# A change to a kernel

A Trainium2 kernel in raw Bass. Each change is traced through the code before it is run; then its result is given, and at the end why.

## The inputs

The reference program's inputs, by name, type and shape:

~~~text
x: float32 [12500, 64]
src: int32 [200000]
dst: int32 [200000]
edge_attr_16: float32 [200000, 16]
edge_attr_64: float32 [200000, 64]
edge_weight1: float32 [200000, 1]
node_vec1: float32 [12500, 1]
L0_gnn_Wq: float32 [64, 64]
L0_gnn_bq: float32 [64]
L0_gnn_W_src: float32 [64, 64]
L0_gnn_b_src: float32 [64]
L0_gnn_W_dst: float32 [64, 64]
L0_gnn_W_fc1: float32 [64, 64]
L0_gnn_b_fc1: float32 [64]
L0_gnn_W_fc2: float32 [64, 64]
L0_gnn_b_fc2: float32 [64]
L0_gnn_W_fc3: float32 [64, 64]
L0_gnn_b_fc3: float32 [64]
L0_gnn_W_kv: float32 [64, 128]
L0_gnn_b_kv: float32 [128]
L0_gnn_W_proj: float32 [64, 64]
L0_gnn_b_proj: float32 [64]
L1_gnn_W: float32 [64, 64]
L1_gnn_b: float32 [64]
L2_gnn_weight1: float32 [64, 64]
L2_gnn_weight2: float32 [64, 64]
L3_gnn_W: float32 [64, 64]
L3_gnn_a: float32 [144, 1]
~~~

## The kernel

This version passes the check below. Parts that the changes do not touch are left out, as marked.

~~~python
import concourse.bass as bass
from concourse import mybir
from contextlib import ExitStack
I32 = mybir.dt.int32
F32 = mybir.dt.float32
BF16 = mybir.dt.bfloat16
ALU = mybir.AluOpType
ACT = mybir.ActivationFunctionType
AX = mybir.AxisListType
DVE_ONLY = (mybir.EngineType.DVE,)
POOL_ONLY = (mybir.EngineType.Pool,)
PE_ONLY = (mybir.EngineType.PE,)
P = 128
C = 64
HEADS = 4
REC = 68
# ... lines 17 to 21 left out
G = 4
RING = 4
# ... lines 24 to 47 left out
def bcast(ap, axis, shape):
    return ap.unsqueeze(axis).to_broadcast(shape)
def constants(nc, sb, sem, K):
    K.ident = sb("ident", [P, P], F32)
    K.identb = sb("identb", [P, P], BF16)
    K.iota = sb("iota", [P, P], F32)
    K.iota4 = sb("iota4", [P, P, SLOTS], BF16)
    K.ident128b = sb("ident128b", [P, P], BF16)
    K.ones = sb("ones", [P, P], F32)
    K.iotac = sb("iotac", [P, 1], F32)
    K.zero = sb("zero", [P, P], BF16)
    s_zero, s_made = sem("const_zeroed"), sem("const_made")
    with nc.Block() as block:
        @block.gpsimd
        def _(pool):
# ... lines 63 to 66 left out
            nc.gpsimd.memset(K.zero[:, :], 0.0).then_inc(s_made, 1)
# ... lines 68 to 78 left out
def sort_edges(nc, sem, counts, D, K, dram, A, Al, krow, KB, fills, fills32):
# ... lines 80 to 84 left out
    with ExitStack() as ctx:
# ... lines 86 to 109 left out
        rows = sb("rows", [P, 3], F32)
# ... lines 111 to 121 left out
        earlier = sb("earlier", [P, 2, P], F32)
# ... lines 123 to 234 left out
        with ExitStack() as pctx:
            hps = [pctx.enter_context(nc.psum_tensor(f"hps{k}", [P, 2, P], F32)) for k in range(2)]
            tps = pctx.enter_context(nc.psum_tensor("tps", [P, 3], F32))
            bps = pctx.enter_context(nc.psum_tensor("bps", [P, 512], F32))
            dps = pctx.enter_context(nc.psum_tensor("dps", [P, 2, P], F32))
            nps = pctx.enter_context(nc.psum_tensor("nps", [P, P], F32))
            kps = [pctx.enter_context(nc.psum_tensor(f"kps{u}", [P, P], F32)) for u in range(2)]
            with nc.Block() as block:
                @block.sync
                def _(sp):
# ... lines 245 to 250 left out
                    sp.dma_start(A[0:A_rows, :].rearrange("(p n t) c -> p n (t c)", p=P, t=16),
                                 bcast(patA[:, :, :].rearrange("p t c -> p (t c)"), 1, [P, NT // 16, 16 * REC])).then_inc(s_fill, 16)
                    for out, pat, w, most in ((Al[0:Al_rows, :], patB[:, :, :].rearrange("p r c -> p (r c)"), NGC * SLOTS * 4, 4 * 272),
                                              (KB[0:D.NCH, :], patK[:, :], NGC * SLOTS, 2 * 272)):
                        piece = largest_piece(w, most)
                        sp.dma_start(out.rearrange("(p n) c -> p (n c)", p=P).rearrange("p (m w) -> p m w", w=piece),
                                     bcast(pat[:, 0:piece], 1, [P, w // piece, piece])).then_inc(s_fill, 16)
# ... lines 258 to 261 left out
                def _(act):
# ... lines 263 to 268 left out
                    for pat, given in ((patY, fills), (patZ, fills32)):
                        for out, n, w in given:
                            nc.scalar.dma_start(out.rearrange("p (m q) c -> p m (q c)", q=4), bcast(pat[:, 0:4 * w], 1, [P, n // 4, 4 * w])).then_inc(s_fill2, 16)
                @block.vector
                def _(dve):
                    dve.sem_inc(s_h, 2)
                    with dve.Fori(0, NG // 2) as i:
                        for u in range(2):
# ... lines 277 to 280 left out
                            nc.vector.tensor_tensor(
                                onehot[:, u, HI, :, 0:NB, :], bcast(K.iota4[:, 0:NB, 0:2], 1, [P, 2 * PAIRS, NB, 2]),
                                bcast(keys(HI), 2, [P, 2 * PAIRS, NB, 2]), ALU.is_equal)
                            nc.vector.tensor_tensor(
                                onehot[:, u, LO, :, :, :], bcast(K.iota4[:, :, 0:2], 1, [P, 2 * PAIRS, P, 2]),
                                bcast(keys(LO), 2, [P, 2 * PAIRS, P, 2]), ALU.is_equal).then_inc(s_oh, 1)
                @block.tensor
                def _(pe):
                    zero = K.zero
# ... lines 290 to 293 left out
                    nc.tensor.matmul(hps[0][:, :, :], zero[:, :], bcast(zero[:, :], 1, [P, 2, P]), start=True, stop=False)
                    nc.tensor.matmul(hps[1][:, 0, :], zero[:, :], zero[:, :], start=True, stop=False)
# ... lines 296 to 305 left out
                    nc.tensor.matmul(hps[0][:, :, :], zero[:, :], bcast(zero[:, :], 1, [P, 2, P]), start=False, stop=True)
                    nc.tensor.matmul(hps[1][:, 0, :], zero[:, :], zero[:, :], start=False, stop=True).then_inc(s_h, 1)
# ... lines 308 to 313 left out
            with nc.Block() as block:
                @block.vector
                def _(dve):
# ... lines 317 to 339 left out
                    for part in range(3):
                        step(dve, nc.vector.tensor_copy(K.dl3[:, :, part], dlf[:, :]))
                        if part < 2:
                            step(dve, nc.vector.tensor_tensor(dlf[:, :], dlf[:, :], K.dl3[:, :, part], ALU.subtract))
# ... lines 344 to 389 left out
        s_xt, s_xc, s_m1, s_h1, s_m2, s_h2, s_m3 = (sem("attr_turned"), sem("attr_copied"), sem("fc1_done"), sem("silu1_done"),
                                                    sem("fc2_done"), sem("silu2_done"), sem("fc3_done"))
# ... lines 392 to 394 left out
        with nc.Block() as block:
            @block.sync
            def _(sp):
                def loads(i, rows_hi, after=None):
                    for u in range(2):
                        g = i * 2 + u
                        if after is not None:
# ... lines 402 to 406 left out
                        if after is not None:
# ... lines 408 to 412 left out
                        if after is not None:
# ... lines 414 to 435 left out
            def onehots(g, u, part):
                k, h, half = parts[part]
                first = k * PAIRS + half * (PAIRS // 2)
                nc.vector.tensor_tensor(
                    onehot[:, u, h, first:first + PAIRS // 2, :, :], bcast(K.iota4[:, :, 0:2], 1, [P, PAIRS // 2, P, 2]),
                    bcast(hilo[:, bass.ds(g, 1), h, k, half * (SG // 2):(half + 1) * (SG // 2)].rearrange("p o (q t) -> p (o q) t", t=2), 2,
                          [P, PAIRS // 2, P, 2]), ALU.is_equal).then_inc(s_one, 1)
            @block.vector
            def _(dve):
                def weights(g, u):
                    v = 1 - u
                    dve.wait_ge(s_m3, g + 1)
                    nc.vector.tensor_tensor(rec[:, v, :, 0:C], xps[v][:, :].rearrange("p (t c) -> p t c", c=C),
                                            bcast(w1[:, bass.ds(g * SG, SG)], 2, [P, SG, C]), ALU.mult).then_inc(s_rec, 1)
# ... lines 450 to 457 left out
                for part in range(NK):
                    onehots(0, 0, part)
                counted(-1, -1)
                with dve.Fori(0, NG // 2) as i:
                    for u in range(2):
                        g = i * 2 + u
                        dve.wait_ge(s_ea[u], (i + 1) * 64)
                        nc.vector.tensor_tensor(prod16[:, :, :], ea16[:, u, :, :], bcast(a16[:, :], 1, [P, SG, 16]), ALU.mult).then_inc(s_p16, 1)
                        dve.wait_ge(s_rb[u], (i + 1) * 32)
                        dve.wait_ge(s_kc, g + 1)
                        for c in range(PAIRS):
# ... lines 469 to 489 left out
                            for part in (2 * c, 2 * c + 1):
                                if part < NK:
                                    onehots(g + 1, 1 - u, part)
# ... lines 493 to 537 left out
            def _(pe):
# ... lines 539 to 548 left out
                nc.tensor.matmul(xps[1][:, :], K.zero[:, :], bcast(K.zero[:, :], 1, [P, 4, P]), start=True, stop=True).then_inc(s_m3, 1)
# ... lines 550 to 607 left out
def skewed(eng, n, stages, enter=None):
    first = max(a for a, _ in stages)
    lastly = -min(min(a for a, _ in stages), 0)
    def step(i, u, low, high):
        for ahead, run in stages:
            q = u + ahead
            if low is not None and q < low or high is not None and q >= high:
# ... lines 615 to 618 left out
    def body(i, last):
        if enter is not None:
# ... lines 621 to 628 left out
        self.sem = s
# ... lines 630 to 648 left out
def wait(eng, s, value):
    if isinstance(value, int) and value <= 0:
        return
    if isinstance(s, Count):
        eng.wait_ge(s.sem, value + s.base)
    else:
        eng.wait_ge(s, value)
def loop(eng, n, body):
    body(0, n == 1)
    if n > 2:
        with eng.Fori(1, n - 1) as i:
# ... lines 660 to 665 stand in the diff
    rows = kin + 1 if bias else kin
    with ExitStack() as ctx:
        fed = ctx.enter_context(nc.sbuf_tensor(f"{name}_fed", [P, 2, 4, kin], F32))
        fedT = ctx.enter_context(nc.sbuf_tensor(f"{name}_fedT", [P, 2, 4 * P], F32))
        stage = ctx.enter_context(nc.sbuf_tensor(f"{name}_stage", [P, 2, 4, tw], F32))
        turned = [ctx.enter_context(nc.psum_tensor(f"{name}_turned{u}", [P, 4 * P], F32)) for u in range(2)]
        prod = [[ctx.enter_context(nc.psum_tensor(f"{name}_prod{u}{c}", [P, 4, w], F32)) for c, w in enumerate(widths)]
                for u in range(2)]
        s_fed, s_turn, s_copy, s_mm, s_ev = (counts.get("node_fed"), counts.get("node_turned"), counts.get("node_copied"),
# ... lines 675 to 677 left out
        with nc.Block() as block:
            @block.gpsimd
            def _(pool):
                nc.gpsimd.memset(stage[:, :, :, :], 0.0).then_inc(s_one.sem, 1)
                if carrier is not None:
                    carrier.carry(pool, carried)
            @block.vector
            def _(dve):
# ... lines 686 to 694 left out
                def body(i, last):
                    for u in range(2):
                        g = i * 2 + u
                        wait(dve, s_mm, g + 1)
                        if table is not None:
                            wait(dve, s_tab[u], i * 16)
                        evict(dve, g, [prod[u][c][:, :, :] for c in range(len(widths))], stage[:, u, :, :]).then_inc(s_ev.sem, 1)
# ... lines 702 to 715 left out
            def _(pe):
                def body(i, last):
                    for u in range(2):
# ... lines 719 to 726 left out
                        wait(pe, s_ev, g - 1)
# ... lines 728 to 735 left out
            if table is not None:
                @block.sync
                def _(sp):
                    view = table.rearrange("(g j p) c -> p g j c", j=4, p=P)
                    def body(i, last):
                        for u in range(2):
                            g = i * 2 + u
                            wait(sp, s_ev, g + 1)
# ... lines 744 to 747 left out
        finished(*[(s, 2 * n) for s in (s_fed, s_turn, s_copy, s_mm, s_ev)], (s_one, 2 if bias else 1),
                 *[(s, 16 * n) for s in s_tab if table is not None])
def layer_norm(nc, counts, D, K, name, out=None):
    NB = D.NB
    with ExitStack() as ctx:
# ... lines 753 to 758 left out
        with nc.Block() as block:
            @block.vector
            def _(dve):
# ... lines 762 to 764 left out
                nc.vector.tensor_tensor(K.x[:, :, :], K.x[:, :, :], bcast(m[:, :], 2, [P, NB, C]), ALU.subtract).then_inc(s_c.sem, 1)
# ... lines 766 to 770 left out
                nc.vector.tensor_tensor(K.x[:, :, :], K.x[:, :, :], bcast(v[:, :], 2, [P, NB, C]), ALU.mult).then_inc(s_x.sem, 1)
# ... lines 772 to 777 left out
            if out is not None:
# ... lines 779 to 794 left out
def score_edges(nc, sem, counts, D, K, A, tabS, tabD, wkv, al, V):
    NT = D.NT
    n = NT // BODY
    with ExitStack() as ctx:
        def sb(nm, s, d=F32):
            return ctx.enter_context(nc.sbuf_tensor(nm, s, d))
        def ps(nm, s, d=F32):
            return ctx.enter_context(nc.psum_tensor(nm, s, d))
        rec = sb("sc_rec", [P, RING, G, REC])
        idx = sb("sc_idx", [P, RING, G], I32)
        rows = sb("sc_rows", [P, RING, G, C])
        oh = sb("sc_oh", [P, 2, G, P], BF16)
# ... lines 807 to 823 left out
        with nc.Block() as block:
# ... lines 825 to 875 left out
            def _(pe):
                pe.wait_ge(s_one, 1)
                held = {}
                def turn_onehot(i, u):
# ... lines 880 to 882 left out
                    for j in range(G):
                        m = nc.tensor.transpose(ot[:, j, :], oh[:, u % 2, j, :], K.identb[:, :])
# ... lines 885 to 916 left out
            def _(dve):
                def prep(i, u):
# ... lines 919 to 924 left out
                    nc.vector.tensor_tensor(oh[:, u % 2, :, :], bcast(K.iota[:, :], 1, [P, G, P]),
                                            bcast(K.kl[0][:, bass.ds(g * G, G)], 2, [P, G, P]), ALU.is_equal).then_inc(s_oh, 1)
# ... lines 927 to 950 left out
def segment_softmax(nc, counts, D, K, name, X, heads, k, carrier):
# ... lines 952 to 954 left out
    with ExitStack() as ctx:
# ... lines 956 to 971 left out
        tps = [ctx.enter_context(nc.psum_tensor(f"{name}_t{u}", [P, P], F32)) for u in range(deep)]
        rps = [ctx.enter_context(nc.psum_tensor(f"{name}_r{u}", [1, 2, 2, P], F32)) for u in range(2)]
        cps = [ctx.enter_context(nc.psum_tensor(f"{name}_c{u}", [P, 2], F32)) for u in range(2)]
# ... lines 975 to 1003 left out
        with nc.Block() as block:
# ... lines 1005 to 1008 left out
            def _(sp):
                for n, (h, c, w) in enumerate(sends):
                    wait(sp, s_c, n + 1)
                    to = kd[1:NSLOT + 1] if h is None else sd[h]
# ... lines 1013 to 1022 left out
            def _(pe):
# ... lines 1024 to 1042 left out
                for n, (h, c, w) in enumerate(sends):
                    wait(pe, s_c, n - deep + 1)
                    src = keyT[:, c:c + w] if h is None else X[:, c:c + w, h]
# ... lines 1046 to 1125 left out
def weighted_sum(nc, counts, D, K, name, k, V, X, heads, acc, carrier):
# ... lines 1127 to 1129 left out
    with ExitStack() as ctx:
        rows = ctx.enter_context(nc.sbuf_tensor(f"{name}_rows", [P, RING, G, C], F32))
        msg = ctx.enter_context(nc.sbuf_tensor(f"{name}_msg", [P, RING, G, REC], F32))
        oh = ctx.enter_context(nc.sbuf_tensor(f"{name}_oh", [P, RING, G, P], F32))
        other = ctx.enter_context(nc.sbuf_tensor(f"{name}_other", [P, D.NB, width], F32))
        sums = ctx.enter_context(nc.sbuf_tensor(f"{name}_sums", [P, half, G, width], F32))
        part = [ctx.enter_context(nc.psum_tensor(f"{name}_part{u}", [P, G, P], F32)) for u in range(RING)]
        s_sum = counts.get("weigh_sums_copied")
        s_oh, s_mm, s_z, s_ex, s_one = (counts.get(f"weigh_{x}") for x in ("messages", "products", "zeroed", "extras", "onehots"))
        s_acc = [counts.get("weigh_added"), counts.get("weigh_other_added")]
        s_ld = [counts.get(f"weigh_loaded{u}") for u in range(RING)]
        vv = V.rearrange("(g p j) c -> p g j c", j=G, p=P)
        def add(on, eng, y, i, u, blocks):
            if u // half != y:
                return
            for j in range(G):
# ... lines 1146 to 1150 left out
                wait(eng, s_acc[y], done)
                b = blocks[(u - y * half) * G + j]
                to = (acc, other)[y]
                new = part[u][:, j:j + 1, 0:width] if y == 0 else sums[:, u - half, j:j + 1, :]
                on.tensor_tensor(to[:, bass.ds(b, 1), 0:width], to[:, bass.ds(b, 1), 0:width], new, ALU.add).then_inc(s_acc[y].sem, 1)
# ... lines 1156 to 1158 left out
        with nc.Block() as block:
            @block.gpsimd
            def _(pool):
                held = {}
                nc.gpsimd.memset(acc[:, :, :], 0.0).then_inc(s_z.sem, 1)
# ... lines 1164 to 1181 left out
            def _(pe):
                def body(i, last_):
                    for u in range(RING):
# ... lines 1185 to 1188 left out
                        if u < half:
                            wait(pe, s_acc[0], ((i - 1) * half + u + 1) * G)
                        else:
                            wait(pe, s_sum, (i - 1) * half + u - half + 1)
                        for j in range(G):
                            m = nc.tensor.matmul(part[u][:, j, 0:width], oh[:, u, j, :], msg[:, u, j, 0:width], start=True, stop=True)
# ... lines 1195 to 1197 left out
            def _(dve):
                held = {}
                wait(dve, s_z, 2)
                def onehots(i, u):
                    g = i * RING + u
                    wait(dve, s_mm, g - RING + 1)
                    nc.vector.tensor_tensor(oh[:, u, :, :], bcast(K.iota[:, :], 1, [P, G, P]),
                                            bcast(K.kl[k][:, bass.ds(g * G, G)], 2, [P, G, P]), ALU.is_equal).then_inc(s_one.sem, 1)
# ... lines 1206 to 1216 left out
                for y in range(2):
                    wait(dve, s_acc[y], D.NT // 2)
                nc.vector.tensor_tensor(acc[:, :, 0:width], acc[:, :, 0:width], other[:, :, :], ALU.add)
            @block.scalar
            def _(act):
# ... lines 1222 to 1225 left out
                def copy_sums(i, u):
                    if u >= half:
                        wait(act, s_mm, i * RING + u + 1)
                        wait(act, s_acc[1], ((i - 1) * half + u - half + 1) * G)
                        nc.scalar.copy(sums[:, u - half, :, :], part[u][:, :, 0:width]).then_inc(s_sum.sem, 1)
                skewed(act, n, [(2, extras), (0, copy_sums)])
        finished(*[(s, RING * n) for s in (s_oh, s_mm, s_ex, s_one)], *[(s, D.NT // 2) for s in s_acc], (s_z, 2), (s_sum, half * n),
                 *[(s, 16 * n) for s in s_ld])
def read_cells(nc, sem, D, K, Al, kbD, beside_pool, beside_act):
# ... lines 1235 to 1237 left out
    with ExitStack() as ctx:
# ... lines 1239 to 1245 left out
        rowsb = sb("rows", [P, 2, P], BF16)
# ... lines 1247 to 1252 left out
        tps = [ctx.enter_context(nc.psum_tensor(f"rc_t{u}", [P, P], F32)) for u in range(2)]
        lps = [ctx.enter_context(nc.psum_tensor(f"rc_l{u}", [P, BODY, 4], F32)) for u in range(RING)]
# ... lines 1255 to 1275 left out
        with nc.Block() as block:
# ... lines 1277 to 1289 left out
            def _(dve):
                step = stepper(dve, s_v)
                dve.wait_ge(s_ld, 16)
                nc.vector.tensor_tensor(K.keyA[:, :, :], raw[:, :, :, 0], bcast(K.cfirst[:, :], 2, [P, NG, SLOTS]), ALU.subtract)
# ... lines 1294 to 1354 left out
        self.nc, self.D, self.K, self.KB = nc, D, K, KB
# ... lines 1356 to 1366 left out
def turn_keys(nc, sem, D, K, KB, carrier):
# ... lines 1368 to 1372 left out
    with ExitStack() as ctx:
        rows = ctx.enter_context(nc.sbuf_tensor("tk_rows", [P, deep, P], BF16))
        tps = [ctx.enter_context(nc.psum_tensor(f"tk_t{u}", [P, P], BF16)) for u in range(deep)]
# ... lines 1376 to 1404 left out
    return bass.AP(tensor=at.tensor, offset=at.offset + g * (SLOTS * P), ap=[[0, P], [1, SLOTS * P]])
def expand_rows(nc, counts, D, K, name, t3, toA, toB):
    W = 3 * C
    n = D.NG // RING
    lists = [q for q in ((0, K.krA, toA), (1, K.krB, toB)) if q[2] is not None]
    with ExitStack() as ctx:
        def sb(nm, s, d):
            return ctx.enter_context(nc.sbuf_tensor(f"{name}_{nm}", s, d))
        keys = {k: sb(f"keys{k}", [P, RING, SLOTS * P], BF16) for k, _, _ in lists}
        oh = {k: sb(f"oh{k}", [P, 2, SLOTS * P], BF16) for k, _, _ in lists}
# ... lines 1415 to 1420 stand in the diff
        s_ev = {k: counts.get(f"expand_evicted{k}") for k, _, _ in lists}
        s_out = {k: [counts.get(f"expand_stored{k}{u}", k == 0) for u in range(RING)] for k, _, _ in lists}
        with nc.Block() as block:
            @block.sync
            def _(sp):
                def load(i, u):
                    g = i * RING + u
                    for k, kr, _ in lists:
# ... lines 1429 to 1431 left out
                def store(i, u):
                    g = i * RING + u
                    if toB is not None:
                        wait(sp, s_ev[1], g + 1)
# ... lines 1436 to 1438 left out
                for k, _, _ in lists:
# ... lines 1440 to 1442 left out
            def _(pool):
                if toA is not None:
                    for g in range(D.NG):
                        u = g % RING
                        wait(pool, s_ev[0], g + 1)
# ... lines 1448 to 1451 left out
            def _(dve):
                def turn(i, u):
                    g = i * RING + u
                    for k, _, _ in lists:
                        wait(dve, s_key[k][u], (i + 1) * 16)
                        wait(dve, s_mm[k], g - 1)
                        nc.vector.tensor_scalar(oh[k][:, u % 2, :], keys[k][:, u, :], K.iotac[:, :], None, ALU.is_equal).then_inc(s_oh[k].sem, 1)
                def evict(i, u):
                    g = i * RING + u
                    if toA is not None:
                        wait(dve, s_mm[0], g + 1)
                        wait(dve, s_out[0][u], i * 16)
                        nc.vector.tensor_copy(stage[0][:, u, 0:2, :], rows[0][u % 2][0][:, :, 0:W])
                        nc.vector.tensor_copy(stage[0][:, u, 2:4, :], rows[0][u % 2][1][:, :, 0:W]).then_inc(s_ev[0].sem, 1)
                skewed(dve, n, [(2, turn), (0, evict)])
            @block.scalar
            def _(act):
                def evict(i, u):
                    g = i * RING + u
                    if toB is not None:
                        wait(act, s_mm[1], g + 1)
                        wait(act, s_out[1][u], i * 16)
                        nc.scalar.copy(stage[1][:, u, 0:2, :], rows[1][u % 2][0][:, :, 0:W])
                        nc.scalar.copy(stage[1][:, u, 2:4, :], rows[1][u % 2][1][:, :, 0:W]).then_inc(s_ev[1].sem, 1)
                skewed(act, n, [(0, evict)])
            @block.tensor
            def _(pe):
                held = {}
# ... lines 1480 to 1495 stand in the diff
def sum_rows(nc, counts, D, K, name, acc, fromB, fromA):
    W = 3 * C
    n = D.NG // RING
    lists = [q for q in ((0, K.keyA, fromB), (1, K.keyB, fromA)) if q[2] is not None]
    with ExitStack() as ctx:
        def sb(nm, s, d):
# ... lines 1502 to 1508 stand in the diff
        s_acc = counts.get("sum_added")
        L = len(lists)
        with nc.Block() as block:
            @block.sync
            def _(sp):
                if fromA is not None:
                    def load(i, u):
# ... lines 1516 to 1521 left out
            def _(pool):
                if fromB is not None:
# ... lines 1524 to 1529 left out
            def _(dve):
                held = {}
                def onehots(i, u):
                    g = i * RING + u
                    for k, keys, _ in lists:
                        wait(dve, s_mm[k], g - 1)
                        nc.vector.tensor_tensor(oh[k][:, u % 2, :, :], K.iota4[:, :, :],
                                                bcast(keys[:, bass.ds(g, 1), :].rearrange("p o r -> p (o r)"), 1, [P, P, SLOTS]),
                                                ALU.is_equal).then_inc(s_oh[k].sem, 1)
                def add(i, u):
                    g = i * RING + u
                    for q, (k, _, _) in enumerate(lists):
# ... lines 1542 to 1548 stand in the diff
                                                                           min_val=0, max_val=D.blocks - 1, skip_runtime_bounds_check_because=CLAMPED)[1]
                skewed(dve, n, [(1, onehots), (0, add)], blocks)
            @block.tensor
            def _(pe):
# ... lines 1553 to 1565 stand in the diff
        finished((s_acc, L * D.NG))
def attention_rows(nc, counts, D, K, name, t3, YB, XB, dn):
    W = C + 2
    n = D.NG // RING
    with ExitStack() as ctx:
        def sb(nm, s, d=F32):
            return ctx.enter_context(nc.sbuf_tensor(f"{name}_{nm}", s, d))
        keys = [sb(f"keys{k}", [P, RING, SLOTS * P], BF16) for k in range(2)]
# ... lines 1574 to 1579 stand in the diff
        s_ev = [counts.get(f"expand_evicted{k}") for k in range(2)]
        s_out = [[counts.get(f"expand_stored{k}{u}", k == 0) for u in range(RING)] for k in range(2)]
        s_one = counts.get("expand_ones")
        view = XB[0:D.NCH, :].rearrange("(g p) c -> p g c", p=P)
        with nc.Block() as block:
            @block.sync
            def _(sp):
# ... lines 1587 to 1592 left out
                def store(i, u):
                    g = i * RING + u
                    wait(sp, s_ev[1], g + 1)
# ... lines 1596 to 1602 left out
            def _(pool):
# ... lines 1604 to 1606 left out
                for g in range(D.NG):
                    u = g % RING
                    wait(pool, s_ev[0], g + 1)
# ... lines 1610 to 1613 left out
            def _(dve):
                wait(dve, s_one, 2)
                def turn(i, u):
                    g = i * RING + u
                    for k in range(2):
                        wait(dve, s_key[k][u], (i + 1) * 16)
                        wait(dve, s_mm[k], g - 1)
                        nc.vector.tensor_scalar(oh[k][:, u % 2, :], keys[k][:, u, :], K.iotac[:, :], None, ALU.is_equal).then_inc(s_oh[k].sem, 1)
                def evict(i, u):
# ... lines 1623 to 1628 left out
                    nc.vector.tensor_copy(dn[:, 0, bass.ds(g, 1), :].rearrange("p o r -> p (o r)"), of[:, :, C + 1]).then_inc(s_ev[0].sem, 1)
                skewed(dve, n, [(2, turn), (0, evict)])
            @block.scalar
            def _(act):
                wait(act, s_one, 2)
                def evict(i, u):
# ... lines 1635 to 1639 left out
                    nc.scalar.copy(dn[:, 1, bass.ds(g, 1), :].rearrange("p o r -> p (o r)"), of[:, :, C + 1]).then_inc(s_ev[1].sem, 1)
                skewed(act, n, [(0, evict)])
            @block.tensor
            def _(pe):
                held = {}
                def products(i, u):
                    g = i * RING + u
                    for k in range(2):
                        wait(pe, s_oh[k], g + 1)
                        wait(pe, s_ev[k], g - 1)
                        for r in range(SLOTS):
                            for part in range(3):
                                m = nc.tensor.matmul(rows[k][u % 2][:, r, :], oh[k][:, u % 2, r * P:(r + 1) * P],
# ... lines 1653 to 1662 stand in the diff
        finished((s_one, 2))
QUAD = 4
AHEAD = 3
FAR = 2.0 ** 100
def attention_maxima(nc, counts, D, K, name, XB, YB, score, tops):
    W = C + 2
    n = D.NG // (RING * QUAD)
    NQ = 2 * QUAD * SLOTS
    with ExitStack() as ctx:
# ... lines 1672 to 1675 left out
        rows = [sb(f"rows{k}", [P, 2, QUAD, SLOTS, W]) for k in range(2)]
        g4 = sb("g4", [P, 2, 2, QUAD, SLOTS])
        rest = sb("rest", [P, NQ])
        gp = sb("gp", [P, 2, 3, NQ], BF16)
        gT = sb("gT", [3 * NQ, 2, P], BF16)
        pick = sb("pick", [3 * NQ, NQ, P], BF16)
        junk = sb("junk", [P, 2, SLOTS * P], BF16)
        gm = sb("gm", [P, 2, 2 * QUAD])
# ... lines 1684 to 1689 stand in the diff
        s_g, s_kept, s_gp, s_t, s_tc, s_pen, s_w, s_max, s_top, s_r = (counts.get(f"top_{x}") for x in (
            "scores", "kept", "parts", "turned", "turned_copied", "penalties", "spread", "reduced", "raised", "rests"))
        view = YB[0:D.NCH, :].rearrange("(g p) c -> p g c", p=P)
        with nc.Block() as block:
            @block.sync
            def _(sp):
                def load(i, u):
# ... lines 1697 to 1707 left out
            def _(pool):
                for part in range(3):
                    nc.gpsimd.memset(pick[part * NQ:(part + 1) * NQ, :, :], 0.0).then_inc(s_pick.sem, 1)
                wait(pool, s_pick, 3)
                for part in range(3):
                    nc.gpsimd.affine_select(out=pick[part * NQ:(part + 1) * NQ, :, :], in_=pick[part * NQ:(part + 1) * NQ, :, :],
# ... lines 1714 to 1765 left out
            def _(pe):
# ... lines 1767 to 1771 left out
                    nc.tensor.transpose(tp[u % 2][:, :], gp[:, u % 2, :, :].rearrange("p a e -> p (a e)"), K.identb[:, :]).then_inc(s_t.sem, 1)
                def spread(i, u):
                    q = i * RING + u
                    wait(pe, s_tc, q + 1)
                    for k in range(2):
                        for v in range(QUAD):
                            wait(pe, s_max, q * 2 * QUAD + k * QUAD + v - QUAD + 1)
# ... lines 1779 to 1784 stand in the diff
                held = {}
                def scores(i, u):
                    q = i * RING + u
                    w = u % 2
                    for k in range(2):
                        need = (i * (RING // 2) + u // 2 + 1) * 16
# ... lines 1791 to 1825 left out
def attention_sums(nc, counts, D, K, name, XB, YB, score, M3, accT):
    W = C + 2
# ... lines 1828 to 1830 left out
    with ExitStack() as ctx:
# ... lines 1832 to 1835 left out
        rows = [sb(f"rows{k}", [P, 2, QUAD, SLOTS, W]) for k in range(2)]
        most, arg, z = [K.spare[:, m * 4 * QUAD * SLOTS:(m + 1) * 4 * QUAD * SLOTS].rearrange("p (w k v r) -> p w k v r", w=2, k=2, r=SLOTS)
                        for m in range(3)]
        if D.NG >= RING * P:
            oh = K.ecA[:, 0:RING * P, :].rearrange("p (w n) r -> p w (n r)", w=RING).rearrange("p w (r v) -> p w r v", r=SLOTS)
        else:
            oh = sb("oh", [P, RING, SLOTS, P])
        msg = K.kl[0][:, 0:RING * SLOTS * W].rearrange("p (w r c) -> p w r c", w=RING, r=SLOTS)
        lps = [ctx.enter_context(nc.psum_tensor(f"{name}_l{u}", [P, NQ, 4], F32)) for u in range(2)]
        part = [ctx.enter_context(nc.psum_tensor(f"{name}_part{u}", [W, 1, P], F32)) for u in range(RING)]
        s_key = [[counts.get(f"expand_keys_loaded{k}{u}") for u in range(2)] for k in range(2)]
        s_in = [[counts.get(f"sum_rows_in{k}{u}", k == 0) for u in range(2)] for k in range(2)]
        s_acc = counts.get("sum_added")
# ... lines 1849 to 1852 left out
        with nc.Block() as block:
# ... lines 1854 to 1896 left out
            def _(pe):
# ... lines 1898 to 1910 left out
                def products(i, u):
                    q = i * RING + u
                    for e in range(E):
                        wait(pe, s_oh, q * E + e + 1)
                        wait(pe, s_msg, q * E + e + 1)
                        wait(pe, s_acc, q * E + e - RING + 1)
                        for r in range(SLOTS):
                            m = nc.tensor.matmul(part[e % RING][:, 0, :], msg[:, e % RING, r, :], oh[:, e % RING, r, :],
# ... lines 1919 to 1929 left out
            def _(dve):
# ... lines 1931 to 1947 left out
                def onehots(q, e):
# ... lines 1949 to 1951 left out
                    nc.vector.tensor_tensor(oh[:, e % RING, :, :], bcast(K.iota[:, :], 1, [P, SLOTS, P]), bcast(of, 2, [P, SLOTS, P]),
# ... lines 1953 to 1956 left out
                def sums(first, end):
                    def run(i, u):
                        q = i * RING + u
                        for e in range(first, end):
# ... lines 1961 to 1964 left out
                            wait(dve, s_acc, q * E + e)
                            b = held[k][u * QUAD + v]
                            nc.vector.tensor_tensor(accT[:, bass.ds(b, 1), :], accT[:, bass.ds(b, 1), :], part[e % RING][:, :, :], ALU.add).then_inc(s_acc.sem, 1)
# ... lines 1968 to 1977 left out
        finished((s_acc, 2 * D.NG), *[(s, NQs) for s in (s_l, s_m, s_a, s_z)], *[(s, 2 * D.NG) for s in (s_oh, s_msg, s_mm)])
def turn_sums(nc, counts, D, K, name, accT, xt, den):
    W = C + 2
    pieces = [(c, min(4, D.blocks - c)) for c in range(0, D.blocks, 4)]
    n = len(pieces)
    with ExitStack() as ctx:
        back = [ctx.enter_context(nc.psum_tensor(f"{name}_back{u}", [P, 4, W], F32)) for u in range(2)]
        s_t, s_c = counts.get("sums_turned"), counts.get("sums_added")
        with nc.Block() as block:
            @block.tensor
            def _(pe):
                for g, (c, w) in enumerate(pieces):
                    wait(pe, s_c, g - 1)
                    for j in range(w):
                        m = nc.tensor.transpose(back[g % 2][:, j, :], accT[:, c + j, :], K.ident[0:W, 0:W])
# ... lines 1993 to 2000 left out
def load_params(nc, sem, D, K, dram, sb, cells):
    K.w_tab = sb("w_tab", [C + 1, 3 * C], F32)
    K.w_kv = sb("w_kv", [C + 1, 2 * C], F32)
    K.w_proj = sb("w_proj", [C + 1, C], F32)
    K.w_l1 = sb("w_l1", [C + 1, C], F32)
    K.w_l2 = sb("w_l2", [P, C], F32)
    K.w_l3 = sb("w_l3", [C, C + 2], F32)
    s_p, s_z, s_t, s_d = sem("node_params"), sem("node_params_zeroed"), sem("node_params_turned"), sem("node_params_steps")
    with ExitStack() as ctx:
# ... lines 2010 to 2012 left out
        tps = ctx.enter_context(nc.psum_tensor("w_l1_t", [C, C], F32))
        s_nz, s_x = sem("nodes_zeroed"), sem("nodes_loaded")
        def zero(pool):
# ... lines 2016 to 2046 left out
        cells(zero, loads)
# ... lines 2048 to 2077 left out
def build(nc, dram, out):
    D = Dims(dram["x"].shape[0], dram["src"].shape[0])
    K = Shared()
    NB, NT, NSLOT = D.NB, D.NT, D.NSLOT
    with ExitStack() as ctx:
# ... lines 2083 to 2090 left out
        K.cfirst = sb("cell_group_node", [P, NG], F32)
        K.cblk = sb("cell_group_block", [1, 2, NG + BODY], I32)
        K.deg = sb("degrees", [P, 2, NB], F32)
        K.dl3 = sb("chunk_shift", [P, P, 3], BF16)
# ... lines 2095 to 2100 left out
        K.krA = rows_dram("dst_key_rows", NG * SLOTS, P, BF16)
        K.krB = rows_dram("src_key_rows", NG * SLOTS, P, BF16)
# ... lines 2103 to 2112 left out
        K.spare = al_scope.enter_context(nc.sbuf_tensor("first_node", [P, max(NT, 13 * P)], F32))
        K.first = K.spare[:, 0:NT].unsqueeze(1)
        K.blk = al_scope.enter_context(nc.sbuf_tensor("tile_block", [1, 1, NT + G], I32))
        sort_edges(nc, sem, counts, D, K, dram, A, Al, krow, KB, fills, fills32)
        K.keyA = sb("dst_in_block", [P, NG, SLOTS], BF16)
        K.keyB = sb("src_in_block", [P, NG, SLOTS], BF16)
        K.ecA = sb("cell_edge_term", [P, NG, SLOTS], F32)
        K.cidx = sb("chunk_by_src", [P, NG], I32)
        K.cfrom = sb("chunk_read_by_src", [P, NG], I32)
        K.x = sb("x_nodes", [P, NB, C], F32)
        load_params(nc, sem, D, K, dram, sb, lambda zero, loads: read_cells(nc, sem, D, K, Al, kbD, zero, loads))
        carrier = KeyCarrier(nc, sem, D, K, KB)
        K.kl = [al_scope.enter_context(nc.sbuf_tensor("key_in_block", [P, max(NT, 13 * P)], F32))]
        V = rows_dram("rows_in_order", NSLOT, C, F32)
        with ExitStack() as l1:
# ... lines 2128 to 2139 left out
            acc = l1.enter_context(nc.sbuf_tensor("acc0", [P, NB, REC], F32))
            weighted_sum(nc, counts, D, K, "ws0", 0, V, al, HEADS, acc, carrier)
            turn_keys(nc, sem, D, K, KB, carrier)
            den = l1.enter_context(nc.sbuf_tensor("den0", [P, NB, HEADS], F32))
            vector_block(nc, counts, "den_steps", [
                ("v", lambda e: e.tensor_single_scalar(den[:, :, :], acc[:, :, C:C + HEADS], 1e-16, ALU.add)),
                ("v", lambda e: e.reciprocal(den[:, :, :], den[:, :, :]))])
            def feed(dve, g, o):
                return nc.vector.tensor_tensor(o.rearrange("p j (h d) -> p j h d", h=HEADS),
                                               acc[:, bass.ds(g * 4, 4), 0:C].rearrange("p j (h d) -> p j h d", h=HEADS),
# ... lines 2150 to 2171 left out
        with ExitStack() as l2:
# ... lines 2173 to 2197 left out
            acc3 = l2.enter_context(nc.sbuf_tensor("acc1", [P, NB, 3 * C], F32))
# ... lines 2199 to 2209 left out
            vector_block(nc, counts, "layer2_steps", [
                ("v", lambda e: e.tensor_tensor(own, own, acc3[:, :, C:2 * C], ALU.add)),
                ("v", lambda e: e.tensor_tensor(own, own, acc3[:, :, 2 * C:3 * C], ALU.add)),
                ("v", lambda e: e.tensor_tensor(own, own, bcast(scale[:, 0, :], 2, [P, NB, C]), ALU.mult)),
                ("v", lambda e: e.tensor_tensor(K.x[:, :, :], K.x[:, :, :], own, ALU.add))])
        layer_norm(nc, counts, D, K, "ln1")
        with ExitStack() as l3:
            fn = l3.enter_context(nc.sbuf_tensor("scaled_x", [P, NB, C], F32))
            tmp = l3.enter_context(nc.sbuf_tensor("layer3_tmp", [P, 2, 4, C], F32))
            with ExitStack() as t:
                t3 = t.enter_context(nc.sbuf_tensor("table2", [P, NB, 3 * C], BF16))
                rest = t.enter_context(nc.sbuf_tensor("table2_rest", [P, NB, C], F32))
                vector_block(nc, counts, "layer3_table", [
                    ("v", lambda e: e.tensor_tensor(fn[:, :, :], K.x[:, :, :], bcast(scale[:, 1, :], 2, [P, NB, C]), ALU.mult)),
                    *split_into(None, lambda part: t3[:, :, part * C:(part + 1) * C], fn[:, :, :], rest[:, :, :])])
                expand_rows(nc, counts, D, K, "ex2", t3, None, XB)
            acc3 = l3.enter_context(nc.sbuf_tensor("acc2_parts", [P, NB, 3 * C], F32))
# ... lines 2227 to 2231 left out
            acc = acc3[:, :, 0:C]
            vector_block(nc, counts, "layer3_sums", [
                ("v", lambda e: e.tensor_tensor(acc, acc, acc3[:, :, C:2 * C], ALU.add)),
                ("v", lambda e: e.tensor_tensor(acc, acc, acc3[:, :, 2 * C:3 * C], ALU.add))])
            def feed(dve, g, o):
                ds = bass.ds(g * 4, 4)
                nc.vector.tensor_copy(o[:, :, 0:C], acc[:, ds, :])
                return nc.vector.tensor_tensor(o[:, :, C:2 * C], acc[:, ds, :], fn[:, ds, :], ALU.mult)
# ... lines 2240 to 2251 left out
        W = C + 2
        tab = node_dram("layer4_table", W)
# ... lines 2254 to 2257 left out
        with ExitStack() as l4:
            dn = l4.enter_context(nc.sbuf_tensor("own_terms", [P, 2, NG, SLOTS], F32))
            tops = l4.enter_context(nc.sbuf_tensor("tops", [P, 4, NB], F32))
            with ExitStack() as t:
                t3 = t.enter_context(nc.sbuf_tensor("table3", [P, NB, 3 * W], BF16))
                rest = t.enter_context(nc.sbuf_tensor("table3_rest", [P, 2, 4, W], F32))
# ... lines 2264 to 2267 left out
                def evict(dve, g, prods, stage):
# ... lines 2269 to 2276 left out
                    chain(1, nc.vector.tensor_copy(t3[:, ds, 0:W], prods[0]))
                    chain(2, nc.vector.tensor_tensor(own(half3), prods[0], t3[:, ds, 0:W], ALU.subtract))
                    chain(3, nc.vector.tensor_copy(t3[:, ds, W:2 * W], own(half3)))
                    chain(4, nc.vector.tensor_tensor(own(half3), own(half3), t3[:, ds, W:2 * W], ALU.subtract))
                    nc.vector.tensor_copy(t3[:, ds, 2 * W:3 * W], own(half3))
                    return nc.vector.tensor_copy(stage, prods[0])
                node_stage(nc, counts, D, K, "lin3", C, K.w_l3, (W,), feed, evict, tab, bias=False)
                attention_rows(nc, counts, D, K, "ex3", t3, YB3, XB3, dn)
            vector_block(nc, counts, "top_start", [("v", lambda e: e.tensor_copy(tops[:, :, :], bcast(sd[:, 0, :], 1, [P, 4, NB])))])
            attention_maxima(nc, counts, D, K, "mx3", XB3, YB3, score, [tops[:, m, :] for m in range(4)])
            flat = score[:, :, :, :].rearrange("p k g r -> p (k g r)")
            vector_block(nc, counts, "top_steps", [
# ... lines 2289 to 2294 left out
                *split_into(None, lambda part: M3[:, :, part], node[:, 0, :], node[:, 1, :])])
        accT = sb("acc3_turned", [W, D.blocks, P], F32)
# ... lines 2297 to 2303 left out
def own_attention(nc, sem, counts, D, K, tab, sd, node, accT):
    NB = D.NB
    with ExitStack() as ctx:
# ... lines 2307 to 2313 left out
        vector_block(nc, counts, "own_steps", [
# ... lines 2315 to 2319 left out
            ("v", lambda e: e.tensor_tensor(xt[:, :, :], xt[:, :, :], bcast(node[:, 1, :], 2, [P, NB, C]), ALU.mult))])
        turn_sums(nc, counts, D, K, "bk3", accT, xt, node[:, 2, :])
        vector_block(nc, counts, "shares", [
            ("v", lambda e: e.reciprocal(node[:, 3, :], node[:, 2, :])),
            ("v", lambda e: e.tensor_tensor(xt[:, :, :], xt[:, :, :], bcast(node[:, 3, :], 2, [P, NB, C]), ALU.mult)),
            ("v", lambda e: e.tensor_tensor(K.x[:, :, :], K.x[:, :, :], xt[:, :, :], ALU.add))])
def kernel(**inputs):
# ... lines 2327 to 2332 left out
    for name, value in inputs.items():
        a = _np.ascontiguousarray(value)
        arrays[f"in_{name}_dram"] = a
        dram[name] = nc.dram_tensor(f"in_{name}_dram", a.shape, _mybir.dt.from_np(a.dtype), kind="ExternalInput").ap()
    out = nc.dram_tensor("out_x", inputs["x"].shape, F32, kind="ExternalOutput").ap()
# ... lines 2338 to 2340 left out
~~~

## The check

Each version is built for the chip and then run in the instruction-level simulator with its race detector on. The run must end, and the outputs must be finite and agree with the reference within bounds. A version can fail by a data race, a semaphore race, a deadlock, NaN or inf, wrong values, a read of memory that it has not written, or a refusal by the build. The simulator fills memory that was never written with NaN and refuses most reads of bytes that still belong to an earlier tile.

## Change 1, to the kernel above

~~~diff
--- before.py
+++ after.py
@@ -660,6 +660,10 @@
             body(i, False)
     if n > 1:
         body(n - 1, True)
+def occupy(nc, K, bank, times):
+    w = bank.shape[1] // P
+    for _ in range(times):
+        nc.tensor.matmul(bank[:, :], K.zero[:, :], bcast(K.zero[:, :], 1, [P, w, P]), start=True, stop=True)
 def node_stage(nc, counts, D, K, name, kin, weights, widths, feed, evict, table=None, bias=True, carrier=None, carried=0):
     n = D.NB // 8
     tw = table.shape[1] if table is not None else 4
@@ -1415,6 +1419,7 @@
         stage = {k: sb(f"stage{k}", [P, RING, SLOTS, W], BF16) for k, _, _ in lists}
         rows = {k: [[ctx.enter_context(nc.psum_tensor(f"{name}_rows{k}{u}{h}", [P, 2, 256], F32)) for h in range(2)] for u in range(2)]
                 for k, _, _ in lists}
+        idle = ctx.enter_context(nc.psum_tensor(f"{name}_idle", [P, 4 * P], F32)) if len(lists) == 1 else None
         s_key = {k: [counts.get(f"expand_keys_loaded{k}{u}") for u in range(RING)] for k, _, _ in lists}
         s_oh = {k: counts.get(f"expand_onehots{k}") for k, _, _ in lists}
         s_mm = {k: counts.get(f"expand_products{k}") for k, _, _ in lists}
@@ -1480,16 +1485,21 @@
                 def products(i, u):
                     g = i * RING + u
                     for k, _, _ in lists:
+                        wait(pe, s_ev[k], g - 1)
+                        if idle is None:
+                            occupy(nc, K, rows[k][u % 2][1][:, :, :].rearrange("p r c -> p (r c)"), 1)
                         wait(pe, s_oh[k], g + 1)
-                        wait(pe, s_ev[k], g - 1)
                         for r in range(SLOTS):
                             m = nc.tensor.matmul(rows[k][u % 2][r // 2][:, r % 2, 0:W], oh[k][:, u % 2, r * P:(r + 1) * P],
                                                  t3[:, bass.ds(held[k][u], 1), :].rearrange("p o c -> p (o c)"), start=True, stop=True)
                         m.then_inc(s_mm[k].sem, 1)
+                    if idle is not None:
+                        occupy(nc, K, idle, 1)
                 def blocks(i):
                     for k, _, _ in lists:
                         held[k] = nc.values_load_multi_w_load_instructions(K.cblk[0:1, k, bass.ds(i * RING, RING)], engines=PE_ONLY,
                                                                            min_val=0, max_val=D.blocks - 1, skip_runtime_bounds_check_because=CLAMPED)[1]
+                occupy(nc, K, rows[0][0][0][:, :, :].rearrange("p r c -> p (r c)") if idle is None else idle, 24)
                 skewed(pe, n, [(0, products)], blocks)
         for k, _, _ in lists:
             finished(*[(s, 16 * n) for s in s_key[k]], (s_oh[k], D.NG), (s_mm[k], D.NG), (s_ev[k], D.NG), *[(s, 16 * n) for s in s_out[k]])
@@ -1502,7 +1512,7 @@
             return ctx.enter_context(nc.sbuf_tensor(f"{name}_{nm}", s, d))
         oh = {k: sb(f"oh{k}", [P, 2, P, SLOTS], BF16) for k, _, _ in lists}
         rows = {k: sb(f"rows{k}", [P, RING, SLOTS, W], BF16) for k, _, _ in lists}
-        part = {k: [ctx.enter_context(nc.psum_tensor(f"{name}_part{k}{u}", [P, 1, W], F32)) for u in range(RING)] for k, _, _ in lists}
+        part = {k: [ctx.enter_context(nc.psum_tensor(f"{name}_part{k}{u}", [P, 1, 4 * P], F32)) for u in range(RING)] for k, _, _ in lists}
         s_in = {k: [counts.get(f"sum_rows_in{k}{u}", k == 0) for u in range(RING)] for k, _, _ in lists}
         s_oh = {k: counts.get(f"sum_onehots{k}") for k, _, _ in lists}
         s_mm = {k: counts.get(f"sum_products{k}") for k, _, _ in lists}
@@ -1542,7 +1552,7 @@
                         wait(dve, s_mm[k], g + 1)
                         wait(dve, s_acc, g * L + q)
                         b = held[k][u]
-                        nc.vector.tensor_tensor(acc[:, bass.ds(b, 1), :], acc[:, bass.ds(b, 1), :], part[k][u][:, :, :], ALU.add).then_inc(s_acc.sem, 1)
+                        nc.vector.tensor_tensor(acc[:, bass.ds(b, 1), :], acc[:, bass.ds(b, 1), :], part[k][u][:, :, 0:W], ALU.add).then_inc(s_acc.sem, 1)
                 def blocks(i):
                     for k, _, _ in lists:
                         held[k] = nc.values_load_multi_w_load_instructions(K.cblk[0:1, k, bass.ds(i * RING, RING)], engines=DVE_ONLY,
@@ -1553,13 +1563,15 @@
                 def products(i, u):
                     g = i * RING + u
                     for k, _, _ in lists:
+                        wait(pe, s_acc, (g - RING + 1) * L)
+                        occupy(nc, K, part[k][u][:, 0, :], 1)
                         wait(pe, s_oh[k], g + 1)
                         wait(pe, s_in[k][u], (i + 1) * 16)
-                        wait(pe, s_acc, (g - RING + 1) * L)
                         for r in range(SLOTS):
-                            m = nc.tensor.matmul(part[k][u][:, 0, :], oh[k][:, u % 2, :, r], rows[k][:, u, r, :],
+                            m = nc.tensor.matmul(part[k][u][:, 0, 0:W], oh[k][:, u % 2, :, r], rows[k][:, u, r, :],
                                                  start=r == 0, stop=r == SLOTS - 1)
                         m.then_inc(s_mm[k].sem, 1)
+                occupy(nc, K, part[0][0][:, 0, :], 24)
                 skewed(pe, n, [(0, products)])
         for k, _, _ in lists:
             finished(*[(s, 16 * n) for s in s_in[k]], (s_oh[k], D.NG), (s_mm[k], D.NG))
@@ -1574,6 +1586,7 @@
         oh = [sb(f"oh{k}", [P, 2, SLOTS * P], BF16) for k in range(2)]
         stage = [sb(f"stage{k}", [P, RING, SLOTS, W]) for k in range(2)]
         rows = [[ctx.enter_context(nc.psum_tensor(f"{name}_rows{k}{u}", [P, SLOTS, W], F32)) for u in range(2)] for k in range(2)]
+        idle = ctx.enter_context(nc.psum_tensor(f"{name}_idle", [P, 4 * P], F32))
         s_key = [[counts.get(f"expand_keys_loaded{k}{u}") for u in range(RING)] for k in range(2)]
         s_oh = [counts.get(f"expand_onehots{k}") for k in range(2)]
         s_mm = [counts.get(f"expand_products{k}") for k in range(2)]
@@ -1653,10 +1666,12 @@
                                                      t3[:, bass.ds(held[k][u], 1), part * W:(part + 1) * W].rearrange("p o c -> p (o c)"),
                                                      start=part == 0, stop=part == 2)
                         m.then_inc(s_mm[k].sem, 1)
+                    occupy(nc, K, idle, 1)
                 def blocks(i):
                     for k in range(2):
                         held[k] = nc.values_load_multi_w_load_instructions(K.cblk[0:1, k, bass.ds(i * RING, RING)], engines=PE_ONLY,
                                                                            min_val=0, max_val=D.blocks - 1, skip_runtime_bounds_check_because=CLAMPED)[1]
+                occupy(nc, K, idle, 24)
                 skewed(pe, n, [(0, products)], blocks)
         for k in range(2):
             finished(*[(s, 16 * n) for s in s_key[k]], (s_oh[k], D.NG), (s_mm[k], D.NG), (s_ev[k], D.NG), *[(s, 16 * n) for s in s_out[k]])
@@ -1684,6 +1699,7 @@
         far = sb("far", [P, 1])
         tp = [ctx.enter_context(nc.psum_tensor(f"{name}_t{u}", [3 * NQ, P], BF16)) for u in range(2)]
         wide = [ctx.enter_context(nc.psum_tensor(f"{name}_wide{u}", [P, SLOTS, P], F32)) for u in range(QUAD)]
+        idle = ctx.enter_context(nc.psum_tensor(f"{name}_idle", [P, 3 * P], F32))
         s_key = [[counts.get(f"expand_keys_loaded{k}{u}") for u in range(2)] for k in range(2)]
         s_in = [[counts.get(f"sum_rows_in{k}{u}", k == 0) for u in range(2)] for k in range(2)]
         s_pick, s_far = counts.get("top_pickers"), counts.get("top_far")
@@ -1779,6 +1795,8 @@
                             for r in range(SLOTS):
                                 m = nc.tensor.matmul(wide[v][:, r, :], pick[:, (k * QUAD + v) * SLOTS + r, :], gT[:, u % 2, :], start=True, stop=True)
                             m.then_inc(s_w.sem, 1)
+                            occupy(nc, K, idle, 1)
+                occupy(nc, K, idle, 32)
                 skewed(pe, n, [(1, turn), (0, spread)])
             @block.vector
             def _(dve):
~~~

### Trace

1. The diff in order.
 - `occupy` is new: `times` matmuls of `K.zero` by a broadcast of `K.zero` over `w * P` columns, start and stop both true, no increment.
 - `expand_rows` allocates PSUM `idle` [P, 512] F32 for one list only.
 - Its `products` moves `wait(pe, s_ev[k], g - 1)` up. With two lists it occupies `rows[k][u % 2][1]`, with one list it occupies `idle`. 24 matmuls go first, on `rows[0][0][0]` or `idle`.
 - `sum_rows` widens `part` from W to 4 * P columns, and its read and matmuls narrow to `0:W`.
 - Its `s_acc` wait moves up, an occupy of `part[k][u]` follows, and 24 go first on `part[0][0]`.
 - `attention_rows` gets `idle` [P, 512], one occupy per product step, and 24 first.
 - `attention_maxima` gets `idle` [P, 384], one occupy per (k, v), and 32 first.

2. Operands of `occupy`. For a 512-column bank `w = 512 // 128 = 4`; the moving operand is [P, 4, 128] and the output [P, 512]. For 384 columns w = 3 and both sides count 384. The rearranged `rows` is [P, 2*256] = [P, 512], contiguous, and `part[k][u][:, 0, :]` is [P, 512]. The flat output against a 3-D moving operand has the form of `nc.tensor.matmul(xps[1][:, :], K.zero[:, :], bcast(K.zero[:, :], 1, [P, 4, P]), ...)`. Both inputs are bf16 in SBUF and the output is fp32 in PSUM, at most 512 columns and 2048 bytes. The Trainium skill's PSUM page limits one matmul output to one bank, which holds here if each tensor begins on a bank.

3. Does each PSUM tensor begin on a bank? In `attention_rows`, `rows` is 4 * 66 * 4 = 1056 bytes. Packed tightly, the second tensor would span 1056 to 2112, and its r = 3 slice, at 1848 to 2112, would cross byte 2048. In `sort_edges`, `bps` of 2048 bytes follows a 12-byte `tps`. Both shapes build only with each tensor on a bank of its own, so the new tensors start on banks as well.

4. Bank totals.
 - `expand_rows`, two lists: 2 * 2 * 2 = 8 banks, no `idle`. One list: 4 + 1 = 5.
 - `sum_rows`, two lists: 2 * RING = 8 tensors of 512 * 4 = 2048 bytes, so 16 KiB, exactly full. They held eight banks before at 768 bytes each. One list: 4.
 - `attention_rows`: 4 + 1 = 5.
 - `attention_maxima`: `tp` 2, `wide` 4, `idle` 1, so 7.
 Each set is entered on that function's own `ctx`. No printed outer scope holds PSUM across these calls. SBUF does not grow.

5. Who writes `K.zero` before the first read? `nc.gpsimd.memset(K.zero[:, :], 0.0).then_inc(s_made, 1)` in the constants block fills all 128 columns, and `sort_edges` already feeds it to PE. Its values are finite zeros, so the products are zeros and no NaN arises. No printed line writes it again.

6. `expand_rows`, two lists, run by hand. At g = 0 and g = 1 the waits on s_ev are for -1 and 0, so `wait` returns. PE zeroes `rows[k][g][1]`, waits for s_oh, and writes all four slices with start=True. At g = 2, u % 2 = 0, s_ev >= 1 means the evict of g = 0 is done. The increment is attached to the second copy, which reads exactly the bank that is zeroed. At g = 5, s_ev >= 4 covers evict 3, the previous user of half 1. The last g = NG - 1 waits for NG - 2. Could a zero land after the products and erase them? The Trainium skill's TensorE page states that MATMULs start and complete in program order, so the zero lands first. DVE or ACT reads only at s_mm >= g + 1, carried by the last real matmul of that list. The moved wait had to be met before these products anyway.

7. Could the new wait order deadlock? For g, s_ev >= g - 1 needs evicts up to g - 2, which need products up to g - 2, all issued earlier on PE. DVE runs `turn` two steps ahead of `evict`, and `turn` g waits for s_mm >= g - 1. With g = 4: turn 4 needs products up to g = 2, and PE reaches these with s_oh = 3. Nothing points forward.

8. The 24 opening matmuls on `rows[0][0][0]`. The products for g = 0, k = 0 overwrite them later on the same queue, and no reader comes before s_mm = 1. With one list, is `rows[0]` a missing key? "ex2" passes `None, XB`, so only k = 1 exists. The Python conditional then takes `idle` and never evaluates `rows[0]`. That closes.

9. `sum_rows`, L = 2. At g = 0..3, (g - 3) * L <= 0, no wait. At g = 4 the wait is for 2: both adds of g = 0, the prior users of `part[0][0]` and `part[1][0]`. At g = 9 it is for 12, the adds of g = 0..5, and the slot of u = 1 was last used by g = 5. The zero, with stop=True, precedes r = 0 with start=True, so the accumulation starts afresh; r = 1..3 then add to columns 0:192. Groups never interleave within one bank. DVE reads [P, 1, 192] against acc [P, 1, 192], and columns 192:512 are never read.

10. `part[0][0]` is unconditional here. Key 0 needs `fromB`. Layer 3 expands by source into XB, and a sum by destination over XB uses `(0, K.keyA, fromB)`, so key 0 is the natural one. The call line itself is left out; nothing printed makes `fromB` None.

11. `attention_rows`: `idle` is touched by PE alone, in its own bank. The occupy follows both lists' increments and lies between groups, and as `idle` is in its own bank, no zero region of `rows` is cleared. The opening 24 wait on nothing and need nothing but `K.zero`.

12. `attention_maxima`: one occupy follows each `m.then_inc(s_w.sem, 1)`, and its target is a bank apart from `tp` and `wide`. A matmul on `idle` cannot clear bits there. Four-slice `wide` groups each have start and stop true and are complete before it.

13. Trailing unsignalled occupies: the last matmul on `idle` has no increment, and its bank is later handed to another tensor. Does block exit cover completion? `weighted_sum` ends its vector block with a `tensor_tensor` into `acc` without an increment, and later phases read `acc`; block exit therefore orders outstanding engine work. The counts in `finished` are untouched, since `occupy` increments nothing.

14. Weighing. No certain fault appears. The riskiest new access is the full-bank zero write to `part[k][u]` and `rows[k][u % 2][1]`, banks that DVE or ACT read. The moved waits `wait(pe, s_acc, (g - RING + 1) * L)` and `wait(pe, s_ev[k], g - 1)` precede it and close it. The remaining doubt is the unprinted `sum_rows` call and the full eight banks. The forecast is a pass.

Verdict before the run: it passes the check (chance of passing: 88 in 100).

### Result

The version passed the check. It also gave the right result on a Trainium2 chip.

## Why change 1 passed

A near version failed with a data race:

~~~text
PsumBankConflict: PSUM bank conflict (core 0): Activation READ(ex1_rows100) and the earlier PE WRITE(ex1_rows100) both use PSUM bank 4, partitions 0-31, and nothing orders them: the earlier instruction is PE instruction #19931 and engine Activation is only synchronized with PE instructions through #19929.
Prior Instruction I-25732 :  PE Matmult out=[dt.float32@ex1_rows100_set+192:[[512, 128], [256, 2], [1, 64]]] in=[dt.bfloat16@zero_set:[[128, 128], [0, 2], [1, 64]], dt.bfloat16@zero_set:[[128, 128], [1, 128]]] start_tensor_calc=True stop_tensor_calc=True tile_size=(128, 128) tile_position=(0, 0) 
[cut]
~~~

From that version to this one:

~~~diff
--- before.py
+++ after.py
@@ -1486,26 +1486,19 @@
                     g = i * RING + u
                     for k, _, _ in lists:
+                        wait(pe, s_ev[k], g - 1)
+                        if idle is None:
+                            occupy(nc, K, rows[k][u % 2][1][:, :, :].rearrange("p r c -> p (r c)"), 1)
                         wait(pe, s_oh[k], g + 1)
-                        wait(pe, s_ev[k], g - 1)
                         for r in range(SLOTS):
                             m = nc.tensor.matmul(rows[k][u % 2][r // 2][:, r % 2, 0:W], oh[k][:, u % 2, r * P:(r + 1) * P],
                                                  t3[:, bass.ds(held[k][u], 1), :].rearrange("p o c -> p (o c)"), start=True, stop=True)
                         m.then_inc(s_mm[k].sem, 1)
-                        if idle is None:
-                            beside(k, u, 2)
                     if idle is not None:
                         occupy(nc, K, idle, 1)
-                def beside(k, u, times):
-                    for _ in range(times):
-                        nc.tensor.matmul(rows[k][u % 2][0][:, :, W:W + C], K.zero[:, :], bcast(K.zero[:, 0:C], 1, [P, 2, C]),
-                                         start=True, stop=True)
                 def blocks(i):
                     for k, _, _ in lists:
                         held[k] = nc.values_load_multi_w_load_instructions(K.cblk[0:1, k, bass.ds(i * RING, RING)], engines=PE_ONLY,
                                                                            min_val=0, max_val=D.blocks - 1, skip_runtime_bounds_check_because=CLAMPED)[1]
-                if idle is None:
-                    beside(0, 0, 96)
-                else:
-                    occupy(nc, K, idle, 24)
+                occupy(nc, K, rows[0][0][0][:, :, :].rearrange("p r c -> p (r c)") if idle is None else idle, 24)
                 skewed(pe, n, [(0, products)], blocks)
         for k, _, _ in lists:
@@ -1571,16 +1564,13 @@
                     g = i * RING + u
                     for k, _, _ in lists:
+                        wait(pe, s_acc, (g - RING + 1) * L)
+                        occupy(nc, K, part[k][u][:, 0, :], 1)
                         wait(pe, s_oh[k], g + 1)
                         wait(pe, s_in[k][u], (i + 1) * 16)
-                        wait(pe, s_acc, (g - RING + 1) * L)
                         for r in range(SLOTS):
                             m = nc.tensor.matmul(part[k][u][:, 0, 0:W], oh[k][:, u % 2, :, r], rows[k][:, u, r, :],
                                                  start=r == 0, stop=r == SLOTS - 1)
                         m.then_inc(s_mm[k].sem, 1)
-                    beside((u + 2) % RING, 3 - L)
-                def beside(u, times):
-                    for _ in range(times):
-                        nc.tensor.matmul(part[0][u][:, 0, 2 * P:4 * P], K.zero[:, :], bcast(K.zero[:, :], 1, [P, 2, P]), start=True, stop=True)
-                beside(0, 48)
+                occupy(nc, K, part[0][0][:, 0, :], 24)
                 skewed(pe, n, [(0, products)])
         for k, _, _ in lists:
~~~

The easiest place to break is the filler write into a bank that another engine reads. In `expand_rows` with two lists, `occupy` zeroes all of `rows[k][u % 2][1]`. Before it, `wait(pe, s_ev[k], g - 1)` holds PE until the copies of group g - 2, the bank's last readers, are done. After it come the real matmuls on the same queue, and the last carries `m.then_inc(s_mm[k].sem, 1)`, so ACT's wait at g + 1 also covers the filler. `sum_rows` does the same with `s_acc` before `occupy` and `s_mm` after it.

The near version called `beside(k, u, 2)` after `m.then_inc`. Its write to `rows[k][u % 2][0][:, :, W:W + C]` matches the message: offset 192, two runs of 64 columns in `ex1_rows100`. Activation was synchronized through PE #19929; the conflicting write is #19931. That fits one signalled matmul and then two unsignalled ones, so the second `beside` matmul is likely the write named. ACT reads columns 0:192 only, but the rule, in the message and on the skill's PSUM page, goes by bank and 32-partition quadrant, not by column.

In `sum_rows`, `beside((u + 2) % RING, 3 - L)` likewise wrote an older group's bank with no wait of its own and no increment. Whether that would be reported: not run.

The trace in hindsight. The forecast was right. Step 6 decided it, with step 9 for `sum_rows`: each filler sits after the wait for the bank's reader and before the increment that lets the next reader in. The recounts hold: 1056 bytes, banks 8, 5, 8, 5 and 7, a wait for 2 at g = 4 and for 12 at g = 9. Step 10 rested on the left-out `sum_rows` call, and step 13 inferred from `weighted_sum` that block exit orders unsignalled work. The pass settles both for this build and simulator, the eight full banks of step 4 included. The chip run gave the right result.

To carry over. When filler matmuls are added to a PSUM bank that another engine reads, check that each stands after the wait for the bank's last reader and before the matmul whose increment releases the next one. Writing columns that the reader does not touch does not separate the two accesses.
